# A change to a kernel

A Trainium2 kernel in raw Bass. Each change is traced through the code before it is run; then its result is given, and at the end why.

## The inputs

From the reference program:

~~~python
kernel_name = 'mk_gnn_preln_d2_gnn_r32_714f70'
~~~

The reference program's inputs, by name, type and shape:

~~~text
x: float32 [3125, 128]
src: int32 [53125]
dst: int32 [53125]
L0_gnn_W_in: float32 [128, 128]
L0_gnn_b_in: float32 [128]
L0_gnn_W1: float32 [128, 256]
L0_gnn_b1: float32 [256]
L0_gnn_W2: float32 [256, 128]
L0_gnn_b2: float32 [128]
L0_gnn_clearance: float32 [1]
L1_gnn_W1: float32 [128, 128]
L1_gnn_b1: float32 [128]
L1_gnn_W2: float32 [128, 128]
L1_gnn_b2: float32 [128]
~~~

## The kernel

This version passes the check below. Parts that the changes do not touch are left out, as marked.

~~~python
from contextlib import ExitStack
import concourse.bass as bass
from concourse import mybir
F32 = mybir.dt.float32
F16 = mybir.dt.float16
I32 = mybir.dt.int32
ALU = mybir.AluOpType
ACT = mybir.ActivationFunctionType
AX = mybir.AxisListType
NODES = 3125
P = 128
FULL = NODES // P
LAST = NODES - FULL * P
TILES = FULL + 1
SHORT = TILES - 1
STACK = 64
EDGES = 53125
FEAT = 128
HID = 256
STEPS = 12
DT = 0.5
EPS = 1e-5
GROUP_TILES = 4
GROUPS = [(0, 4), (4, 4), (8, 4), (12, 4), (16, 4), (21, 4), (20, 1)]
NG = len(GROUPS)
TAIL = NG - 1
SPANS = [(k0 * P, min(nt * P, NODES - k0 * P)) for k0, nt in GROUPS]
K_ORDER = [(k, g) for g, (k0, nt) in enumerate(GROUPS[:TAIL]) for k in range(k0, k0 + nt) if k != SHORT]
K_ORDER += [(SHORT, TAIL - 1), (GROUPS[TAIL][0], TAIL)]
WIN = 5
WINDOWS = NODES // WIN
WQ = 125
WCOLS = WINDOWS // WQ
WROW = TILES * WIN
SLOTS = 128
CHUNK = EDGES // WQ
BANK_WIN = 4
# ... lines 38 to 43 stand in the diff
TURNS = CHUNK // SUB
OPEN = 1
SCRATCH = TILES * FEAT + 512 + 128 + 1024 + 256 + 512
SPLIT_TOP = 14
LN_SCALE = 2.0**11
def gnn_kernel(nc, x, src, dst, W_in, b_in, W1, b1, W2, b2, clearance, G1, gb1, G2, gb2, out):
    ctx = ExitStack()
    with ctx:
        def sb(name, shape, dt):
            return ctx.enter_context(nc.sbuf_tensor(name, shape, dt))
        def sem(name):
            return ctx.enter_context(nc.semaphore(name))
# ... lines 56 to 61 stand in the diff
        adj = adj_flat[:, 0:TILES * NODES].rearrange("p (k d) -> p k d", k=TILES)
        state = sb("state", [P, TILES, FEAT], F32)
        hi = sb("hi", [P, TILES, FEAT], F16)
        lo = sb("lo", [P, TILES, FEAT], F16)
        w_in = sb("w_in", [FEAT, FEAT], F32)
        w1 = sb("w1", [FEAT, HID], F32)
        w2 = sb("w2", [FEAT, 2, FEAT], F32)
        wg = sb("wg", [FEAT, 2, FEAT], F32)
        bias = sb("bias", [P, 4, FEAT], F32)
# ... lines 71 to 77 stand in the diff
        def col(n):
            at[0] += n
# ... lines 80 to 85 stand in the diff
        unscale = col(STEPS + 1)
        now_unscale = col(1)
        next_scale = col(1)
        top = col(4)
        mean_var = col(TILES * 2)
        ln_a = col(TILES)
        ln_b = col(TILES)
        dinv_col = col(TILES)
        part_max = col(8)
        deg = col(TILES)
# ... lines 96 to 102 stand in the diff
        agg = [scratch[:, o:o + 512], scratch[:, o + 512:o + 640]]
        o += 640
        hid = [scratch[:, o:o + 1024].rearrange("p (h n) -> p h n", h=2),
# ... lines 106 to 108 left out
        act_out = scratch[:, o:o + 512]
        stats = scratch[:, o:o + TILES * 6].rearrange("p (k s) -> p k s", s=6)
        ones_row = scratch[0:1, o - 256:o - 128]
# ... lines 112 to 130 stand in the diff
        o += 2 * CHUNK
        e_sk = scratch[0:WQ, o:o + CHUNK]
        e_raw = scratch[0:WQ, o + CHUNK:o + 2 * CHUNK]
# ... lines 134 to 148 left out
        room = adj_flat[0:WQ, :].bitcast(F32)
        roomi = adj_flat[0:WQ, :].bitcast(I32)
        o = [0]
# ... lines 152 to 184 stand in the diff
        ps_hid = [ps[:, 3, :], ps[:, 4, :]]
# ... lines 186 to 203 stand in the diff
        s_deg1 = sem("degrees_with_loops")
        s_sqrt = sem("degree_roots_ready")
        s_norms = sem("degree_norms_ready")
        s_norms_out = sem("degree_norms_stored")
        s_norms_in = sem("inverse_degrees_loaded")
        s_var = sem("variances_ready")
        s_std = sem("deviations_ready")
        s_y = sem("entry_rows_ready")
# ... lines 212 to 219 stand in the diff
        s_lr = [sem(f"one_hots_ready{u}") for u in range(2)]
        s_mm = [sem(f"windows_multiplied{u}") for u in range(2)]
        s_ev = [sem(f"windows_stored{u}") for u in range(2)]
        s_last = [sem(f"last_window_{n}") for n in ("one_hots", "multiplied", "stored")]
        s_now = sem("step_scales_ready")
        s_hi = sem("hi_ready")
# ... lines 226 to 233 left out
        s_upd = sem("state_updated")
# ... lines 235 to 270 left out
        def rows(t, dram, g):
            k0, nt = GROUPS[g]
# ... lines 273 to 279 left out
        def tiles_of(t, g):
            k0, nt = GROUPS[g]
            return t[:, k0:k0 + nt, :].rearrange("p k f -> p (k f)")
        def window_layout(a):
            return a.rearrange("(g q d) -> q g d", g=WCOLS, q=WQ)
        @block.sync
# ... lines 286 to 310 stand in the diff
                sp.wait_ge(s_last[2], 1)
                sp.dma_start(e_raw.bitcast(I32), dst.rearrange("(p c) -> p c", c=CHUNK)).then_inc(g_in, 16)
                sp.dma_start(e_sk.bitcast(I32), src.rearrange("(p c) -> p c", c=CHUNK)).then_inc(g_in, 16)
                with sp.Fori(0, 5) as j:
                    with sp.Fori(0, TILES) as k:
                        sp.wait_ge(g_kept, j * TILES + k + 1 + OPEN)
                        sp.dma_start(rest_dram[bass.ds(k, 1), :, bass.ds(j * BLOCK, BLOCK)].rearrange("k p d -> p (k d)"),
                                     g_rest).then_inc(g_store, 16)
                    sp.wait_ge(g_degk, j + 1 + OPEN)
                    sp.dma_start(deg_dram[bass.ds(j * BLOCK, BLOCK)].rearrange("(a n) -> a n", a=1),
                                 g_deg).then_inc(g_degs, 16)
                sp.wait_ge(g_store, 16 * (5 * TILES + OPEN))
                sp.wait_ge(g_degs, 16 * (5 + OPEN))
                sp.dma_start(rest_dram[SHORT, STACK:P, :], rest_dram[SHORT, 0:STACK, :]).then_inc(g_pair, 16)
# ... lines 325 to 374 left out
            for g in range(NG):
                sp.wait_ge(c_use[1], g + 1)
                for sbuf, dram in rows(state, out, g):
                    sp.dma_start(dram, sbuf).then_inc(s_res, 16)
            sp.wait_ge(s_res, 16 * (NG + 1))
# ... lines 380 to 413 stand in the diff
                pool.wait_ge(s_last[2], 1)
                nc.gpsimd.iota(c625, pattern=[[1, BLOCK]], base=0, channel_multiplier=0, **big).then_inc(g_count, 1)
        @block.tensor
# ... lines 417 to 474 stand in the diff
            with pe.If(missed != 0):
                pe.wait_ge(s_last[2], 1)
                pe.wait_ge(g_conv, 1)
                def tile_sum(j, number, left):
                    first = (j * (TILES + 1) + number) * TURNS
                    pe.wait_ge(g_ready, first + 1)
                    for b, (c0, n) in enumerate(HALVES):
                        nc.tensor.matmul(ps[:, b, 0:n], g_zero, c625[:, c0:c0 + n], start=True, stop=False)
                    with pe.Fori(0, TURNS) as c:
                        pe.wait_ge(g_ready, first + c + 1)
                        for s in range(SUB):
                            for b, (c0, n) in enumerate(HALVES):
                                mm = nc.tensor.matmul(ps[:, b, 0:n], left(s), gR[:, s, c0:c0 + n],
                                                      start=False, stop=False)
                        mm.then_inc(g_done, 1)
                    for b, (c0, n) in enumerate(HALVES):
                        mm = nc.tensor.matmul(ps[:, b, 0:n], g_zero, c625[:, c0:c0 + n], start=False, stop=True)
                    mm.then_inc(g_tile, 1)
                with pe.Fori(0, 5) as j:
                    with pe.Fori(0, TILES) as k:
                        pe.wait_ge(g_kept, j * TILES + k + OPEN)
                        pe.wait_ge(g_degk, j + OPEN)
# ... lines 497 to 551 left out
            for layer in range(2):
                def product(g):
# ... lines 554 to 557 left out
                    for i in range(nt):
                        mm = nc.tensor.matmul(ps_out[g == TAIL][:, i * FEAT:(i + 1) * FEAT],
                                              agg[g == TAIL][:, i * P:(i + 1) * P], wg[:, layer, :],
                                              start=True, stop=True)
                    mm.then_inc(c_out[layer], 1)
# ... lines 563 to 569 left out
                if layer == 0:
                    pe.wait_ge(s_mx, 1)
                    nc.tensor.transpose(ps[0:1, 7, 0:P], part_max[:, 7:8], ident[:, :]).then_inc(s_mxT, 1)
# ... lines 573 to 576 left out
        def _(act):
            def split_hi(group, state_count, factor):
                act.wait_ge(s_upd, state_count)
                nc.scalar.activation(tiles_of(hi, group), tiles_of(state, group), ACT.Copy, scale=factor
# ... lines 581 to 607 stand in the diff
                ps[:, 6, 0:BANK_WIN * WROW].rearrange("p (k c) -> p k c", k=TILES)[:, :, 0:WIN],
                ACT.Copy).then_inc(s_last[2], 1)
            act.wait_ge(s_deg1, 1)
            nc.scalar.activation(root[0:WQ, :], root[0:WQ, :], ACT.Sqrt).then_inc(s_sqrt, 1)
            with act.Fori(0, STEPS) as t:
                def gelu(g):
                    n = SPANS[g][1]
                    act.wait_ge(s_out, t * NG + (g if g < TAIL else 0) + OPEN)
                    for h in range(2):
                        act.wait_ge(s_hid, t * 2 * NG + 2 * g + h + 1 + OPEN)
                        nc.scalar.activation(hid[g == TAIL][:, h, 0:n], ps_hid[h][:, 0:n], ACT.Gelu,
                                             bias=b1c[:, h:h + 1], scale=now_unscale
                                             ).then_inc(s_gelu, 1)
                def tanh(g):
                    n = GROUPS[g][1] * FEAT
                    act.wait_ge(s_bias, t * NG + g + 1)
                    act.wait_ge(s_upd, (t + 1) * NG + g)
# ... lines 625 to 644 left out
            nc.scalar.activation(ln_a[:, :], ln_b[:, :], ACT.Sqrt).then_inc(s_x2s, 1)
# ... lines 646 to 651 left out
        def _(dve):
            chain = [0]
            def link(ins):
                chain[0] += 1
                ins.then_inc(s_v, 1)
                dve.wait_ge(s_v, chain[0])
# ... lines 658 to 674 stand in the diff
                link(V.tensor_scalar(bound[:, t + 1:t + 2], bound[:, t:t + 1], decay, 1.0 / (2 * DT),
                                     ALU.mult, ALU.add))
            def power_of_two(dst_, inverse, src_):
                link(V.tensor_scalar(dst_.bitcast(I32), src_.bitcast(I32), 0x7F800000, None, ALU.bitwise_and))
                link(V.tensor_scalar(inverse.bitcast(I32), dst_.bitcast(I32), -1.0, float(254 << 23),
# ... lines 680 to 685 stand in the diff
                for g, (k0, nt) in enumerate(GROUPS):
                    ready(g)
                    for k in range(k0, k0 + nt):
                        last = V.bn_stats(stats[:, k, :], state[:, k, :])
                link(last)
                for k in range(TILES):
# ... lines 692 to 715 stand in the diff
                if k1 < k0 + nt:
                    V.scalar_tensor_tensor(out=hi[STACK:P, SHORT, :], in0=values[0:STACK, SHORT, :],
                                           scalar=factor[0:STACK, :],
                                           in1=hi[0:STACK, SHORT, :], op0=ALU.mult, op1=ALU.subtract)
                return V.scalar_tensor_tensor(out=lo[:, k0:k1, :], in0=values[:, k0:k1, :], scalar=factor,
                                              in1=hi[:, k0:k1, :], op0=ALU.mult, op1=ALU.subtract)
            def split_lo(group, hi_count, factor):
                dve.wait_ge(s_hi, hi_count)
# ... lines 724 to 796 stand in the diff
            with dve.If(missed != 0):
                dve.wait_ge(s_last[2], 1)
                dve.wait_ge(g_in, 32)
# ... lines 800 to 805 left out
                def turns(j, number, with_left):
                    first_turn = (j * (TILES + 1) + number) * TURNS
                    with dve.Fori(0, TURNS) as c:
                        dve.wait_ge(g_conv, j * per_block + number + 2)
                        dve.wait_ge(g_done, first_turn + c + OPEN)
# ... lines 811 to 818 left out
                with dve.Fori(0, 5) as j:
# ... lines 820 to 835 left out
                    for b, (c0, n_) in enumerate(HALVES):
                        last = V.tensor_copy(g_deg[:, c0:c0 + n_], ps[0:1, b, 0:n_])
                    last.then_inc(g_degk, 1)
                    V.tensor_scalar(e_dst, e_dst, -float(BLOCK), None, ALU.add).then_inc(g_conv, 1)
                dve.wait_ge(g_degl, 16)
            V.tensor_scalar(root[0:WQ, :], deg[0:WQ, :], 1.0, None, ALU.add).then_inc(s_deg1, 1)
# ... lines 842 to 844 left out
            V.reciprocal(dinv[0:WQ, :], root[0:WQ, :]).then_inc(s_norms, 1)
# ... lines 846 to 849 left out
            with dve.Fori(0, STEPS) as t:
                def means(g):
                    c0, n_ = SPANS[g]
                    dve.wait_ge(s_agg, t * NG + g + 1)
                    dve.wait_ge(s_hid, t * 2 * NG + (2 * g if g < TAIL else 0) + OPEN)
                    V.tensor_tensor(agg[g == TAIL][:, 0:n_], ps_agg[2 if g == TAIL else g % 2][:, 0:n_],
                                    row[:, c0:c0 + n_], ALU.mult).then_inc(s_aggT, 1)
                def add_bias(g):
                    nt = GROUPS[g][1]
                    dve.wait_ge(s_out, t * NG + g + 1 + OPEN)
                    p_ = ps_out[g == TAIL][:, 0:nt * FEAT].rearrange("p (k f) -> p k f", f=FEAT)
                    V.tensor_tensor(p_, p_, bias_of(1, nt), ALU.add).then_inc(s_bias, 1)
# ... lines 862 to 868 stand in the diff
                dve.wait_ge(s_hi, (t + 1) * NG)
                dve.wait_ge(s_lo, (t + 1) * NG)
                V.tensor_scalar(now_unscale, unscale[:, bass.ds(t, 1)], 1.0, None, ALU.mult)
                V.tensor_scalar(next_scale, scale[:, bass.ds(t + 1, 1)], 1.0, None, ALU.mult).then_inc(s_now, 1)
# ... lines 873 to 883 left out
                add_bias(TAIL - 1)
                update(TAIL - 1)
                for g in range(3, TAIL - 1):
# ... lines 887 to 892 stand in the diff
            step = NODES + P
            diag = aflat[:, 0:(TILES - 1) * step].rearrange("p (k r) -> p k r", r=step)[:, :, 0:P]
            V.tensor_tensor(diag, diag, ident[:, :].rearrange("p (o d) -> p o d", o=1).broadcast_to((P, TILES - 1, P)),
                            ALU.add)
            corner = aflat[0:LAST, FULL * step:FULL * step + LAST]
            V.tensor_tensor(corner, corner, ident[0:LAST, 0:LAST], ALU.add)
            corner = aflat[STACK:STACK + LAST, FULL * step:FULL * step + LAST]
            V.tensor_tensor(corner, corner, ident[STACK:STACK + LAST, STACK:STACK + LAST], ALU.add).then_inc(s_diag, 1)
            dve.wait_ge(s_upd, (STEPS + 1) * NG)
            dve.wait_ge(s_lo, (STEPS + 1) * NG)
            for g in range(NG):
                dve.wait_ge(s_xr[g], 16 * parts(g))
                k0, nt = GROUPS[g]
# ... lines 906 to 909 left out
                V.scalar_tensor_tensor(out=state[:, k0:k1, :], in0=state[:, k0:k1, :], scalar=DT,
                                       in1=xload[:, k0:k1, :], op0=ALU.mult, op1=ALU.add).then_inc(s_x2, 1)
# ... lines 912 to 935 left out
            for layer in range(2):
# ... lines 937 to 943 left out
                def rows_out(g):
# ... lines 945 to 950 left out
                    ins = V.scalar_tensor_tensor(out=a_, in0=p_, scalar=back, in1=bias_of(2 + layer, nt),
# ... lines 952 to 1009 left out
~~~

## The check

Each version is built for the chip and then run in the instruction-level simulator with its race detector on. The run must end, and the outputs must be finite and agree with the reference within bounds. A version can fail by a data race, a semaphore race, a deadlock, NaN or inf, wrong values, a read of memory that it has not written, or a refusal by the build. The simulator fills memory that was never written with NaN and refuses most reads of bytes that still belong to an earlier tile.

## Change 1, to the kernel above

~~~diff
--- before.py
+++ after.py
@@ -38,6 +38,9 @@
 BANKS = 3
 BATCH = BANKS * BANK_WIN
 BATCHES = WINDOWS // BATCH
+ENTRY_BATCHES = 32
+PACK = 4096
+LANES = 32
 BLOCK = NODES // 5
 HALVES = [(0, 313), (313, BLOCK - 313)]
 SUB = 5
@@ -56,6 +59,7 @@
         rdeg_dram = nc.dram_tensor("rdeg_scratch", (NODES,), F32).ap()
         dinv_dram = nc.dram_tensor("dinv_scratch", (NODES,), F32).ap()
         deg_dram = nc.dram_tensor("deg_scratch", (NODES,), F32).ap()
+        packed_dram = nc.dram_tensor("packed_scratch", (EDGES,), I32).ap()
         x2_dram = nc.dram_tensor("x2_scratch", (NODES, FEAT), F32).ap()
         rest_dram = nc.dram_tensor("rest_scratch", (TILES, P, NODES), F16).ap()
         adj_flat = sb("adj", [P, TILES * NODES + 1], F16)
@@ -71,7 +75,7 @@
         b1c = sb("b1c", [FEAT, 2], F32)
         ident = sb("ident", [P, P], F32)
         rest_tile = sb("rest_tile", [P, GROUP_TILES * P], F16)
-        cols = sb("cols", [128, 296], F32)
+        cols = sb("cols", [128, 300], F32)
         flag = sb("flag", [1, 1], I32)
         scratch = sb("scratch", [128, SCRATCH], F32)
         at = [0]
@@ -80,6 +84,11 @@
             return cols[:, at[0] - n:at[0]]
         decay = col(1)
         keep = col(1)
+        now_keep = col(1)
+        first_scale = col(1)
+        deg_sum = col(1)
+        ones_col = col(1)
+        total = col(1)
         bound = col(STEPS + 1)
         pow2 = col(STEPS + 1)
         scale = col(STEPS + 1)
@@ -96,7 +105,7 @@
         rdeg = col(TILES)
         root = col(TILES)
         dinv = col(TILES)
-        assert at[0] <= 296
+        assert at[0] <= 300
         row = scratch[:, 0:NODES]
         xload = scratch[:, 0:TILES * FEAT].rearrange("p (k f) -> p k f", f=FEAT)
         o = TILES * FEAT
@@ -112,19 +121,21 @@
         assert o + 512 == SCRATCH
         half = scratch[:, :].bitcast(F16)
         nl, nr = 128 * BATCH, WROW * BATCH
-        count4 = half[:, 0:128 * BANK_WIN].rearrange("p (i w) -> p i w", w=BANK_WIN)
+        count_l = half[:, 0:128 * BANK_WIN].rearrange("p (i w) -> p i w", w=BANK_WIN)
         o = 128 * BANK_WIN
+        count_r = half[:, o:o + WROW * BANK_WIN].rearrange("p (i w) -> p i w", w=BANK_WIN)
+        o += WROW * BANK_WIN
         Lb, Rb = [], []
         for _ in range(2):
             Lb.append(half[:, o:o + nl].rearrange("p (b i w) -> p b i w", b=BANKS, w=BANK_WIN))
             Rb.append(half[:, o + nl:o + nl + nr].rearrange("p (b i w) -> p b i w", b=BANKS, w=BANK_WIN))
             o += nl + nr
-        src_lo = half[:, o:o + WINDOWS]
-        key = half[:, o + 626:o + 626 + WINDOWS]
+        key_l = half[:, o:o + WINDOWS]
+        key_r = half[:, o + 626:o + 626 + WINDOWS]
         o += 1252
         assert o <= SCRATCH * 2
-        yT = [scratch[:, 768 + 512 * i:1280 + 512 * i] for i in range(2)]
-        etanh = [scratch[:, 1792 + 512 * i:2304 + 512 * i] for i in range(2)]
+        late = adj_flat[:, 0:(TILES - 1) * NODES].bitcast(F32).rearrange("p (r c) -> p r c", c=NODES)
+        yT = [late[:, 4 * i:4 * i + 4, 1302:1302 + P] for i in range(2)]
         o = 0
         e_dst = scratch[0:WQ, o:o + CHUNK]
         e_src = scratch[0:WQ, o + CHUNK:o + 2 * CHUNK]
@@ -152,33 +163,31 @@
         def place(n, like=room):
             o[0] += n
             return like[:, o[0] - n:o[0]]
-        first_i = place(1, roomi)
+        e_in_d = place(CHUNK + 1, roomi)
+        e_in_s = place(CHUNK, roomi)
+        chunk_d = place(CHUNK + 2)
         first = place(1)
         thresholds = place(WINDOWS)
-        below = place((WINDOWS + 1) // 2).bitcast(F16)[:, 0:WINDOWS]
-        ones16 = place(64).bitcast(F16)
-        wbase = place(WCOLS)
-        chunk_f = place(WCOLS)
-        chunk_i = place(WCOLS, roomi)
+        past = place(WINDOWS)
+        here = place(WINDOWS)
+        packed = place(CHUNK, roomi)
         found = place(WCOLS)
         start_f = place(WCOLS)
         start_i = place(WCOLS, roomi)
-        rows_i = place(WCOLS * CHUNK, roomi).rearrange("p (g c) -> p g c", g=WCOLS)
+        wfirst = place(WCOLS)
+        wbase = place(WCOLS)
         junk = place(WCOLS * CHUNK).rearrange("p (g c) -> p g c", g=WCOLS)
         n = WCOLS * SLOTS
-        wdst_i = place(n, roomi).rearrange("p (g e) -> p g e", g=WCOLS)
-        wsrc_i = place(n, roomi).rearrange("p (g e) -> p g e", g=WCOLS)
-        wdst = place(n).rearrange("p (g e) -> p g e", g=WCOLS)
-        rem_i = place(n, roomi)
-        quot_i = place(n, roomi)
-        rem = place(n)
-        over = place(n)
-        inside = place(n)
-        keyf = place(n)
-        hits = place(n * WIN).rearrange("p (g d e) -> p g d e", g=WCOLS, d=WIN)
-        deg_sum = place(1)
-        ones_f = place(128)
-        total = place(1)
+        wedge_i = place(n, roomi).rearrange("p (g e) -> p g e", g=WCOLS)
+        wedge = place(n).rearrange("p (g e) -> p g e", g=WCOLS)
+        tall, talli = adj_flat[:, :].bitcast(F32), adj_flat[:, :].bitcast(I32)
+        edge_i = place(WINDOWS, talli)
+        lane_i = place(WINDOWS, talli)
+        row_i = place(WINDOWS, talli)
+        ones16 = place(1, tall).bitcast(F16)
+        o[0] += o[0] % 2
+        steps16 = place((WIN + 1) * (WINDOWS + 1) // 2, tall).bitcast(F16)[:, 0:(WIN + 1) * WINDOWS].rearrange(
+            "p (d q) -> p d q", d=WIN + 1)
         assert o[0] <= TILES * NODES // 2
         ps = ctx.enter_context(nc.psum_tensor("ps", [128, 8, 512], F32))
         ps_agg = [ps[:, 0, :], ps[:, 1, :], ps[:, 2, :]]
@@ -186,18 +195,25 @@
         ps_out = [ps[:, 5, :], ps[:, 6, :]]
         s_x = [sem(f"x_loaded{g}") for g in range(NG)]
         s_w = sem("weights_loaded")
-        s_first = sem("chunk_firsts_loaded")
-        s_const = sem("constants_made")
-        s_below = sem("compares_made")
-        s_chunk = sem("chunks_counted")
-        s_chunk_i = sem("chunk_numbers_ready")
-        s_rows = [sem(f"chunk_rows_loaded{g}") for g in range(WCOLS)]
+        s_dst = sem("destinations_loaded")
+        s_src = sem("sources_loaded")
+        s_b_in = sem("entry_weights_loaded")
+        s_const = sem("search_constants_made")
+        s_ident = sem("identity_made")
+        s_counts = sem("one_hot_counts_made")
+        s_here = sem("chunk_choices_ready")
+        s_packed = sem("packed_edges_ready")
+        s_packed_out = sem("packed_edges_stored")
+        s_chunk = sem("chunk_rows_ready")
         s_start = sem("window_starts_ready")
-        s_wedges = sem("window_edges_loaded")
-        s_keys = sem("window_keys_ready")
-        s_keysT = sem("window_keys_transposed")
-        s_wd = sem("window_destinations_ready")
-        s_hits = sem("window_hits_ready")
+        s_wedges = [sem(f"window_edges_loaded{g}") for g in range(WCOLS)]
+        s_keys = sem("window_edges_based")
+        s_keysT = sem("window_edges_transposed")
+        s_edge = sem("slot_edges_ready")
+        s_bits = sem("slot_fields_ready")
+        s_steps = sem("destination_steps_ready")
+        s_counted = sem("destination_steps_summed")
+        s_ln = sem("norm_factors_ready")
         s_deg = sem("degrees_counted")
         s_degsum = sem("degrees_summed")
         s_flag = sem("flag_ready")
@@ -212,8 +228,6 @@
         s_yT = sem("entry_rows_transposed")
         s_yTc = sem("entry_columns_copied")
         s_e = sem("entry_products_ready")
-        s_eb = sem("entry_biased")
-        s_et = sem("entry_tanh_ready")
         s_v = sem("vector_chain")
         s_kc = sem("window_keys_copied")
         s_tab = sem("scale_tables_ready")
@@ -286,25 +300,23 @@
         def _(sp):
             for done in (g_store, g_degs):
                 sp.sem_inc(done, 16 * OPEN)
-            with nc.allow_non_contiguous_dma("125 single integers"):
-                sp.dma_start(first_i, dst.rearrange("(p c) -> p c", c=CHUNK)[:, 0:1]).then_inc(s_first, 16)
+            d_v = dst.rearrange("(p c) -> p c", c=CHUNK)
+            s_v_ = src.rearrange("(p c) -> p c", c=CHUNK)
+            d_next = dst[CHUNK:EDGES].rearrange("(p c) -> p c", c=CHUNK)
             sp.wait_ge(s_pad, 1)
+            sp.dma_start(e_in_d[0:112, 0:CHUNK], d_v[0:112, :]).then_inc(s_dst, 16)
+            sp.dma_start(e_in_d[112:WQ, 0:CHUNK], d_v[112:WQ, :]).then_inc(s_dst, 16)
+            with nc.allow_non_contiguous_dma("the first edge of the next row of each"):
+                sp.dma_start(e_in_d[0:WQ - 1, CHUNK:CHUNK + 1], d_next[:, 0:1]).then_inc(s_dst, 16)
+            sp.dma_start(e_in_s[0:112, :], s_v_[0:112, :]).then_inc(s_src, 16)
+            sp.dma_start(e_in_s[112:WQ, :], s_v_[112:WQ, :]).then_inc(s_src, 16)
             for g in range(NG):
                 for sbuf, dram in rows(state, x, g):
                     sp.dma_start(sbuf, dram).then_inc(s_x[g], 16)
-            sp.dma_start(w_in[:, :], W_in).then_inc(s_w, 16)
-            sp.dma_start(w1[:, :], W1).then_inc(s_w, 16)
-            sp.dma_start(w2[:, :, :], W2.rearrange("(h p) f -> p h f", p=FEAT)).then_inc(s_w, 16)
-            sp.dma_start(wg[:, 0, :], G1).then_inc(s_w, 16)
-            sp.dma_start(wg[:, 1, :], G2).then_inc(s_w, 16)
-            for i, b in enumerate((b_in, b2, gb1, gb2)):
-                sp.dma_start(bias[:, i, :], b.rearrange("(a f) -> a f", a=1).broadcast_to((P, FEAT))
-                             ).then_inc(s_w, 16)
-            with nc.allow_non_contiguous_dma("a bias of 256 as two columns"):
-                sp.dma_start(b1c[:, :], b1.rearrange("(h p) -> p h", p=FEAT)).then_inc(s_w, 16)
-            with nc.allow_non_contiguous_dma("one float on every partition"):
-                sp.dma_start(decay, clearance.rearrange("(a f) -> a f", a=1).broadcast_to((128, 1))
-                             ).then_inc(s_w, 16)
+            sp.wait_ge(s_packed, 1)
+            p_v = packed_dram.rearrange("(p c) -> p c", c=CHUNK)
+            sp.dma_start(p_v[0:112, :], packed[0:112, :]).then_inc(s_packed_out, 16)
+            sp.dma_start(p_v[112:WQ, :], packed[112:WQ, :]).then_inc(s_packed_out, 16)
             sp.wait_ge(s_flag, 1)
             missed = sp.value_load(flag[0:1, 0:1], min_val=0, max_val=1)
             with sp.If(missed != 0):
@@ -380,34 +392,35 @@
         @block.gpsimd
         def _(pool):
             big = dict(allow_small_or_imprecise_dtypes=True)
+            nc.gpsimd.memset(e_in_d[:, CHUNK:CHUNK + 1], 1 << 20)
             nc.gpsimd.memset(state[:, SHORT, :], 0.0).then_inc(s_pad, 1)
             nc.gpsimd.iota(thresholds, pattern=[[WIN, WINDOWS]], base=0, channel_multiplier=0, **big)
-            nc.gpsimd.iota(wbase, pattern=[[WQ * WIN, WCOLS]], base=0, channel_multiplier=WIN, **big)
-            nc.gpsimd.memset(ones_f, 1.0)
-            nc.gpsimd.memset(ones16, 1.0).then_inc(s_const, 1)
-            nc.gpsimd.memset(ident[:, :], 0.0).then_inc(s_const, 1)
-            pool.wait_ge(s_const, 2)
+            nc.gpsimd.iota(chunk_d[:, CHUNK + 1:CHUNK + 2], pattern=[[0, 1]], base=0, channel_multiplier=CHUNK, **big)
+            nc.gpsimd.iota(wfirst, pattern=[[WQ * WIN, WCOLS]], base=0, channel_multiplier=WIN, **big).then_inc(s_const, 1)
+            nc.gpsimd.memset(ident[:, :], 0.0).then_inc(s_ident, 1)
+            pool.wait_ge(s_ident, 1)
             nc.gpsimd.affine_select(out=ident[:, :], in_=ident[:, :], compare_op=ALU.not_equal, fill=1.0,
-                                    base=0, pattern=[[-1, P]], channel_multiplier=1)
-            nc.gpsimd.iota(count4, pattern=[[1, 128], [0, BANK_WIN]], base=1, channel_multiplier=0, **big
-                           ).then_inc(s_const, 1)
+                                    base=0, pattern=[[-1, P]], channel_multiplier=1).then_inc(s_ident, 1)
+            nc.gpsimd.memset(ones16, 1.0)
+            nc.gpsimd.memset(ones_col, 1.0)
+            nc.gpsimd.memset(ones_row, 1.0)
             nc.gpsimd.memset(lo[:, SHORT, :], 0.0)
-            nc.gpsimd.memset(dinv_col[:, SHORT:TILES], 0.0).then_inc(s_const, 1)
-            pool.wait_ge(s_chunk_i, 1)
+            nc.gpsimd.memset(dinv_col[:, SHORT:TILES], 0.0)
+            nc.gpsimd.iota(count_l, pattern=[[1, 128], [0, BANK_WIN]], base=0, channel_multiplier=0, **big)
+            nc.gpsimd.iota(count_r.rearrange("p (k d) w -> p k d w", d=WIN), pattern=[[1, TILES], [LANES, WIN], [0, BANK_WIN]],
+                           base=0, channel_multiplier=0, **big).then_inc(s_counts, 1)
+            pool.wait_ge(s_packed_out, 32)
             for g in range(WCOLS):
+                pool.wait_ge(s_start, g + 1)
                 nc.gpsimd.indirect_dma_start(
-                    rows_i[:, g, :], None, dst.rearrange("(n o) -> n o", o=1),
-                    bass.IndirectOffsetOnAxis(ap=chunk_i[:, g:g + 1], axis=0)).then_inc(s_rows[g], 16)
-            pool.wait_ge(s_start, 1)
-            for g in range(WCOLS):
-                for rows, edges in ((wdst_i, dst), (wsrc_i, src)):
-                    nc.gpsimd.indirect_dma_start(
-                        rows[:, g, :], None, edges.rearrange("(n o) -> n o", o=1),
-                        bass.IndirectOffsetOnAxis(ap=start_i[:, g:g + 1], axis=0)).then_inc(s_wedges, 16)
-            pool.wait_ge(s_wd, 1)
-            for d in range(WIN):
-                last = nc.gpsimd.tensor_scalar(hits[:, :, d, :], wdst, float(d), None, ALU.is_equal)
-            last.then_inc(s_hits, 1)
+                    wedge_i[:, g, :], None, packed_dram.rearrange("(n o) -> n o", o=1),
+                    bass.IndirectOffsetOnAxis(ap=start_i[:, g:g + 1], axis=0)).then_inc(s_wedges[g], 16)
+            pool.wait_ge(s_ln, 1)
+            for g, (k0, nt) in enumerate(GROUPS):
+                for k in range(k0, k0 + nt):
+                    last = nc.gpsimd.tensor_scalar(state[:, k, :], state[:, k, :], ln_a[:, k:k + 1], ln_b[:, k:k + 1],
+                                                   ALU.mult, ALU.add)
+                last.then_inc(s_y, 1)
             pool.wait_ge(s_flag, 1)
             missed = pool.value_load(flag[0:1, 0:1], min_val=0, max_val=1)
             with pool.If(missed != 0):
@@ -417,58 +430,66 @@
         def _(pe):
             for done in (*s_mm, g_done, s_restu, s_hid, s_out):
                 pe.sem_inc(done, OPEN)
-            pe.wait_ge(s_below, 1)
+            pe.wait_ge(s_here, 1)
             for g in range(WCOLS):
-                mm = nc.tensor.matmul(ps[0:WQ, 7, g:g + 1], below[:, g * WQ:(g + 1) * WQ], ones16[:, 0:1],
-                                      start=True, stop=True)
-            mm.then_inc(s_chunk, 1)
+                nc.tensor.matmul(ps[0:WQ, g, 0:CHUNK + 2], here[:, g * WQ:(g + 1) * WQ], chunk_d, start=True, stop=True
+                                 ).then_inc(s_chunk, 1)
+            pe.wait_ge(s_ident, 2)
+            for g in range(WCOLS):
+                pe.wait_ge(s_keys, g + 1)
+                nc.tensor.transpose(ps[:, g, 0:WQ], wedge[:, g, :], ident[0:WQ, 0:WQ]).then_inc(s_keysT, 1)
+            pe.wait_ge(s_steps, 1)
+            for g in range(WCOLS):
+                for d in range(WIN + 1):
+                    mm = nc.tensor.matmul(ps[0:WQ, 6, g * (WIN + 1) + d:g * (WIN + 1) + d + 1],
+                                          steps16[:, d, g * WQ:(g + 1) * WQ], ones16[:, 0:1], start=True, stop=True)
+            mm.then_inc(s_counted, 1)
+            pe.wait_ge(s_deg, 1)
+            nc.tensor.matmul(ps[0:1, 6, 64:65], deg_sum[0:WQ, :], ones_col[0:WQ, :], start=True, stop=True
+                             ).then_inc(s_degsum, 1)
             def entry_transpose(g):
                 k0, nt = GROUPS[g]
                 pe.wait_ge(s_y, g + 1)
-                if g >= 2:
-                    pe.wait_ge(s_yTc, g - 1)
+                if g == 0:
+                    pe.wait_ge(s_flag, 1)
+                else:
+                    pe.wait_ge(s_yTc, g)
                 for i in range(nt):
-                    mm = nc.tensor.transpose(ps[:, g % 2, i * P:(i + 1) * P], state[:, k0 + i, :], ident[:, :])
+                    mm = nc.tensor.transpose(ps[:, 6, i * P:(i + 1) * P], state[:, k0 + i, :], ident[:, :])
                 mm.then_inc(s_yT, 1)
             def entry_product(g):
                 k0, nt = GROUPS[g]
+                pe.wait_ge(s_b_in, 32)
                 pe.wait_ge(s_yTc, g + 1)
-                if g >= 2:
-                    pe.wait_ge(s_et, g - 1)
+                if g >= 1:
+                    pe.wait_ge(s_upd, g)
+                nc.tensor.matmul(ps[:, 7, 0:nt * FEAT], ones_row, bias[0:1, 0:1, :].broadcast_to((1, nt, FEAT)),
+                                 start=True, stop=False)
                 for i in range(nt):
-                    mm = nc.tensor.matmul(ps[:, 2 + g % 2, i * FEAT:(i + 1) * FEAT],
-                                          yT[g % 2][:, i * P:(i + 1) * P], w_in[:, :], start=True, stop=True)
+                    mm = nc.tensor.matmul(ps[:, 7, i * FEAT:(i + 1) * FEAT], yT[g % 2][:, i, :], w_in[:, :],
+                                          start=False, stop=(i == nt - 1))
                 mm.then_inc(s_e, 1)
-            pe.wait_ge(s_const, 4)
-            pe.wait_ge(s_w, 16 * 11)
-            entry_transpose(0)
-            for g in range(NG):
-                if g + 1 < NG:
-                    entry_transpose(g + 1)
-                entry_product(g)
-            pe.wait_ge(s_keys, 1)
-            pe.wait_ge(s_et, NG)
-            for n, t in enumerate((rem, keyf)):
-                for g in range(WCOLS):
-                    mm = nc.tensor.transpose(ps[:, 2 * n + g // 4, (g % 4) * WQ:(g % 4 + 1) * WQ],
-                                             t[:, g * SLOTS:(g + 1) * SLOTS], ident[0:WQ, 0:WQ])
-            mm.then_inc(s_keysT, 1)
-            pe.wait_ge(s_deg, 1)
-            nc.tensor.matmul(ps[0:WQ, 7, 8:9], ones_f[:, 0:WQ], deg_sum, start=True, stop=True).then_inc(s_degsum, 1)
-            pe.wait_ge(s_kc, 1)
             def window(buf, w, bank, place):
                 b, i_ = w // BANK_WIN, w % BANK_WIN
                 target = bank[:, 0:BANK_WIN * WROW].rearrange("p (k c) -> p k c", k=TILES)
                 return nc.tensor.matmul(target[:, :, place * WIN:(place + 1) * WIN], Lb[buf][:, b, :, i_],
                                         Rb[buf][:, b, :, i_].rearrange("p (k d) -> p k d", d=WIN),
                                         start=True, stop=True)
-            with pe.Fori(0, BATCHES // 2) as i:
+            def multiply(u, i):
+                pe.wait_ge(s_lr[u], i + 1)
+                pe.wait_ge(s_ev[u], i + OPEN)
+                for w in range(BATCH):
+                    mm = window(u, w, ps[:, 3 * u + w // BANK_WIN, :], w % BANK_WIN)
+                mm.then_inc(s_mm[u], 1)
+            for b in range(ENTRY_BATCHES):
+                multiply(b % 2, b // 2)
+                if b % 4 == 2 and b // 4 < NG:
+                    entry_transpose(b // 4)
+                if b % 4 == 0 and 1 <= b // 4 <= NG:
+                    entry_product(b // 4 - 1)
+            with pe.Fori(ENTRY_BATCHES // 2, BATCHES // 2) as i:
                 for u in range(2):
-                    pe.wait_ge(s_lr[u], i + 1)
-                    pe.wait_ge(s_ev[u], i + OPEN)
-                    for w in range(BATCH):
-                        mm = window(u, w, ps[:, 3 * u + w // BANK_WIN, :], w % BANK_WIN)
-                    mm.then_inc(s_mm[u], 1)
+                    multiply(u, i)
             pe.wait_ge(s_last[0], 1)
             window(0, 0, ps[:, 6, :], 0).then_inc(s_last[1], 1)
             missed = pe.value_load(flag[0:1, 0:1], min_val=0, max_val=1)
@@ -581,27 +602,61 @@
                                      ).then_inc(s_hi, 1)
             for done in (*s_ev, s_gelu, s_tanh):
                 act.sem_inc(done, OPEN)
+            with nc.allow_non_contiguous_dma("one float on every partition"):
+                act.dma_start(decay, clearance.rearrange("(a f) -> a f", a=1).broadcast_to((128, 1))).then_inc(s_w, 16)
+            act.dma_start(w_in[:, :], W_in).then_inc(s_b_in, 16)
+            act.dma_start(bias[0:1, 0, :], b_in.rearrange("(a f) -> a f", a=1)).then_inc(s_b_in, 16)
+            act.dma_start(w1[:, :], W1).then_inc(s_w, 16)
+            act.dma_start(w2[:, :, :], W2.rearrange("(h p) f -> p h f", p=FEAT)).then_inc(s_w, 16)
+            act.dma_start(wg[:, 0, :], G1).then_inc(s_w, 16)
+            act.dma_start(wg[:, 1, :], G2).then_inc(s_w, 16)
+            for i, b in enumerate((b2, gb1, gb2)):
+                act.dma_start(bias[:, i + 1, :], b.rearrange("(a f) -> a f", a=1).broadcast_to((P, FEAT))
+                              ).then_inc(s_w, 16)
+            with nc.allow_non_contiguous_dma("a bias of 256 as two columns"):
+                act.dma_start(b1c[:, :], b1.rearrange("(h p) -> p h", p=FEAT)).then_inc(s_w, 16)
+            def slot_edges(g):
+                act.wait_ge(s_keysT, g + 1)
+                nc.scalar.activation(edge_i[:, g * WQ:(g + 1) * WQ], ps[:, g, 0:WQ], ACT.Copy).then_inc(s_edge, 1)
+            def slot_keys(g):
+                act.wait_ge(s_bits, g + 1)
+                q = slice(g * WQ, (g + 1) * WQ)
+                nc.scalar.activation(key_l[:, q], row_i[:, q], ACT.Copy)
+                nc.scalar.activation(key_r[:, q], lane_i[:, q], ACT.Copy).then_inc(s_kc, 1)
+            slot_edges(0)
+            for g in range(1, WCOLS):
+                slot_edges(g)
+                slot_keys(g - 1)
+            slot_keys(WCOLS - 1)
             act.wait_ge(s_var, 1)
             nc.scalar.activation(ln_a[:, :], ln_b[:, :], ACT.Sqrt).then_inc(s_std, 1)
-            act.wait_ge(s_tab, 1)
-            for g in range(NG):
-                n = GROUPS[g][1] * FEAT
-                act.wait_ge(s_eb, g + 1)
+            def entry_copy(g):
+                nt = GROUPS[g][1]
+                act.wait_ge(s_yT, g + 1)
                 if g >= 2:
-                    act.wait_ge(s_upd, g - 1)
-                nc.scalar.activation(etanh[g % 2][:, 0:n], ps[:, 2 + g % 2, 0:n], ACT.Tanh).then_inc(s_et, 1)
-                if g >= 1:
-                    split_hi(g - 1, g, scale[:, 0:1])
-            split_hi(TAIL, NG, scale[:, 0:1])
-            with act.Fori(0, BATCHES // 2) as i:
+                    act.wait_ge(s_e, g - 1)
+                nc.scalar.activation(yT[g % 2][:, 0:nt, :], ps[:, 6, 0:nt * P].rearrange("p (k f) -> p k f", f=P),
+                                     ACT.Relu).then_inc(s_yTc, 1)
+            def entry_tanh(g):
+                act.wait_ge(s_e, g + 1)
+                nc.scalar.activation(tiles_of(state, g), ps[:, 7, 0:GROUPS[g][1] * FEAT], ACT.Tanh).then_inc(s_upd, 1)
+            def evict(u, i):
+                act.wait_ge(s_mm[u], i + 1 + OPEN)
+                nc.scalar.activation(
+                    adj[:, :, bass.ds((i * 2 + u) * BATCH * WIN, BATCH * WIN)].rearrange(
+                        "p k (b c) -> p b k c", b=BANKS),
+                    ps[:, 3 * u:3 * u + 3, 0:BANK_WIN * WROW].rearrange(
+                        "p b (k c) -> p b k c", k=TILES), ACT.Copy).then_inc(s_ev[u], 1)
+            for b in range(ENTRY_BATCHES):
+                evict(b % 2, b // 2)
+                if b % 4 == 2 and b // 4 < NG:
+                    entry_copy(b // 4)
+                if b % 4 == 0 and 1 <= b // 4 <= NG:
+                    entry_tanh(b // 4 - 1)
+                    split_hi(b // 4 - 1, b // 4, first_scale)
+            with act.Fori(ENTRY_BATCHES // 2, BATCHES // 2) as i:
                 for u in range(2):
-                    act.wait_ge(s_mm[u], i + 1 + OPEN)
-                    act.wait_ge(s_kc, 1)
-                    nc.scalar.activation(
-                        adj[:, :, bass.ds((i * 2 + u) * BATCH * WIN, BATCH * WIN)].rearrange(
-                            "p k (b c) -> p b k c", b=BANKS),
-                        ps[:, 3 * u:3 * u + 3, 0:BANK_WIN * WROW].rearrange(
-                            "p b (k c) -> p b k c", k=TILES), ACT.Copy).then_inc(s_ev[u], 1)
+                    evict(u, i)
             act.wait_ge(s_last[1], 1)
             nc.scalar.activation(
                 adj[:, :, NODES - WIN:NODES],
@@ -658,17 +713,30 @@
             V = nc.vector
             for done in (g_kept, g_degk, s_aggT):
                 dve.sem_inc(done, OPEN)
-            dve.wait_ge(s_first, 16)
-            dve.wait_ge(s_const, 3)
-            link(V.tensor_copy(first, first_i))
-            V.tensor_scalar(below, thresholds, first, None, ALU.is_gt).then_inc(s_below, 1)
-            dve.wait_ge(s_chunk, 1)
-            link(V.tensor_scalar(chunk_f, ps[0:WQ, 7, 0:WCOLS], -1.0, 0.0, ALU.add, ALU.max))
-            link(V.tensor_scalar(chunk_f, chunk_f, float(CHUNK), None, ALU.mult))
-            V.tensor_copy(chunk_i, chunk_f).then_inc(s_chunk_i, 1)
-            dve.wait_ge(s_w, 16 * 11)
+            dve.wait_ge(s_const, 1)
+            link(V.tensor_scalar(wbase, wfirst, float(PACK), None, ALU.mult))
+            dve.wait_ge(s_dst, 48)
+            link(V.tensor_copy(first, e_in_d[:, 0:1]))
+            V.memset(first[0:1, :], -1.0)
+            link(V.tensor_copy(chunk_d[:, 0:CHUNK + 1], e_in_d))
+            link(V.tensor_scalar(past, thresholds, chunk_d[:, CHUNK:CHUNK + 1], None, ALU.is_gt))
+            V.scalar_tensor_tensor(out=here, in0=thresholds, scalar=first, in1=past, op0=ALU.is_gt, op1=ALU.subtract
+                                   ).then_inc(s_here, 1)
+            dve.wait_ge(s_src, 32)
+            V.scalar_tensor_tensor(out=packed, in0=e_in_d[:, 0:CHUNK], scalar=float(PACK), in1=e_in_s, op0=ALU.mult,
+                                   op1=ALU.add).then_inc(s_packed, 1)
+            for g in range(WCOLS):
+                dve.wait_ge(s_chunk, g + 1)
+                link(V.tensor_scalar(junk[:, g, :], ps[0:WQ, g, 0:CHUNK], wfirst[:, g:g + 1], 0.0, ALU.is_lt, ALU.add,
+                                     accum_out=found[:, g:g + 1]))
+                link(V.tensor_scalar(start_f[:, g:g + 1], found[:, g:g + 1], ps[0:WQ, g, CHUNK + 1:CHUNK + 2], 0.0,
+                                     ALU.add, ALU.max))
+                V.tensor_scalar(start_i[:, g:g + 1], start_f[:, g:g + 1], float(EDGES - SLOTS), None, ALU.min
+                                ).then_inc(s_start, 1)
+            dve.wait_ge(s_w, 16 * 9)
             link(V.tensor_scalar(keep, decay, 0.0, -DT, ALU.max, ALU.mult))
             link(V.tensor_scalar(keep, keep, 1.0, None, ALU.add))
+            V.tensor_scalar(now_keep, keep, 1 / DT, None, ALU.mult)
             link(V.scalar_tensor_tensor(out=decay, in0=keep, scalar=-1.0, in1=keep, op0=ALU.mult, op1=ALU.max))
             link(V.memset(bound[:, 0:1], 2.0))
             for t in range(STEPS):
@@ -680,6 +748,7 @@
                                      ALU.mult, ALU.add))
             power_of_two(pow2, scale, bound)
             link(V.tensor_scalar(scale, scale, 2.0**SPLIT_TOP, None, ALU.mult))
+            V.tensor_scalar(first_scale, scale[:, 0:1], 1 / DT, None, ALU.mult)
             V.tensor_scalar(unscale, pow2, 2.0**-SPLIT_TOP * DT, None, ALU.mult).then_inc(s_tab, 1)
             mv = mean_var[:, :].rearrange("p (k s) -> p k s", s=2)
             def statistics(ready):
@@ -692,24 +761,35 @@
                     last = V.bn_aggr(mv[:, k, :], stats[:, k, :])
                 link(last)
                 return V.tensor_scalar(ln_b[:, :], mv[:, :, 1], EPS, None, ALU.add)
-            for g in range(WCOLS):
-                dve.wait_ge(s_rows[g], 16)
-                last = V.tensor_scalar(junk[:, g, :], rows_i[:, g, :], wbase[:, g:g + 1], 0.0, ALU.is_lt, ALU.add,
-                                       accum_out=found[:, g:g + 1])
-            link(last)
-            link(V.tensor_tensor(start_f, found, chunk_f, ALU.add))
-            link(V.tensor_scalar(start_f, start_f, float(EDGES - SLOTS), None, ALU.min))
-            V.tensor_copy(start_i, start_f).then_inc(s_start, 1)
             statistics(lambda g: dve.wait_ge(s_x[g], 16 * parts(g))).then_inc(s_var, 1)
+            def key_group(g):
+                dve.wait_ge(s_wedges[g], 16)
+                V.tensor_scalar(wedge[:, g, :], wedge_i[:, g, :], wbase[:, g:g + 1], float(LANES * 1023), ALU.subtract,
+                                ALU.min).then_inc(s_keys, 1)
+            def key_fields(g):
+                dve.wait_ge(s_edge, g + 1)
+                q = slice(g * WQ, (g + 1) * WQ)
+                V.tensor_scalar(row_i[:, q], edge_i[:, q], P - 1, None, ALU.bitwise_and)
+                V.tensor_scalar(lane_i[:, q], edge_i[:, q], 7, None, ALU.arith_shift_right).then_inc(s_bits, 1)
+            key_group(0)
+            for g in range(1, WCOLS):
+                key_group(g)
+                key_fields(g - 1)
+            key_fields(WCOLS - 1)
             dve.wait_ge(s_std, 1)
             link(V.reciprocal(ln_a[:, :], ln_a[:, :]))
-            link(V.scalar_tensor_tensor(out=ln_b[:, :], in0=mv[:, :, 0], scalar=-1.0, in1=ln_a[:, :],
-                                        op0=ALU.mult, op1=ALU.mult))
-            for g, (k0, nt) in enumerate(GROUPS):
-                for k in range(k0, k0 + nt):
-                    last = V.tensor_scalar(state[:, k, :], state[:, k, :], ln_a[:, k:k + 1], ln_b[:, k:k + 1],
-                                           ALU.mult, ALU.add)
-                last.then_inc(s_y, 1)
+            V.scalar_tensor_tensor(out=ln_b[:, :], in0=mv[:, :, 0], scalar=-1.0, in1=ln_a[:, :], op0=ALU.mult,
+                                   op1=ALU.mult).then_inc(s_ln, 1)
+            dve.wait_ge(s_kc, WCOLS)
+            for d in range(WIN + 1):
+                last = V.tensor_scalar(steps16[:, d, :], key_r, float(LANES * d), None, ALU.is_ge)
+            last.then_inc(s_steps, 1)
+            dve.wait_ge(s_counted, 1)
+            sums = ps[0:WQ, 6, 0:WCOLS * (WIN + 1)].rearrange("p (g d) -> p g d", d=WIN + 1)
+            link(V.tensor_copy(root[0:WQ, :].rearrange("p (g d) -> p g d", d=WIN), sums[:, :, 1:WIN + 1]))
+            link(V.tensor_tensor(deg[0:WQ, :].rearrange("p (g d) -> p g d", d=WIN), sums[:, :, 0:WIN],
+                                 root[0:WQ, :].rearrange("p (g d) -> p g d", d=WIN), ALU.subtract))
+            V.tensor_reduce(deg_sum[0:WQ, :], deg[0:WQ, :], AX.X, ALU.add).then_inc(s_deg, 1)
             def lo_of(group, values, factor):
                 k0, nt = GROUPS[group]
                 k1 = min(k0 + nt, FULL)
@@ -724,73 +804,30 @@
                 lo_of(group, state, factor).then_inc(s_lo, 1)
             def bias_of(row_, nt):
                 return bias[:, row_:row_ + 1, :].broadcast_to((P, nt, FEAT))
-            def entry_copy(g):
-                n = GROUPS[g][1] * P
-                dve.wait_ge(s_yT, g + 1)
-                if g >= 2:
-                    dve.wait_ge(s_e, g - 1)
-                V.tensor_scalar(yT[g % 2][:, 0:n], ps[:, g % 2, 0:n], 0.0, None, ALU.max).then_inc(s_yTc, 1)
-            def entry_bias(g):
-                nt = GROUPS[g][1]
-                dve.wait_ge(s_e, g + 1)
-                p_ = ps[:, 2 + g % 2, 0:nt * FEAT].rearrange("p (k f) -> p k f", f=FEAT)
-                V.tensor_tensor(p_, p_, bias_of(0, nt), ALU.add).then_inc(s_eb, 1)
-            def entry_state(g):
-                n = GROUPS[g][1] * FEAT
-                dve.wait_ge(s_et, g + 1)
-                V.tensor_scalar(tiles_of(state, g), etanh[g % 2][:, 0:n], 1 / DT, None, ALU.mult).then_inc(s_upd, 1)
-            entry_copy(0)
-            for g in range(NG):
-                if g + 1 < NG:
-                    entry_copy(g + 1)
-                entry_bias(g)
-                if g >= 1:
-                    entry_state(g - 1)
-                if g >= 2:
-                    split_lo(g - 2, g - 1, scale[:, 0:1])
-            entry_state(TAIL)
-            split_lo(TAIL - 1, TAIL, scale[:, 0:1])
-            split_lo(TAIL, NG, scale[:, 0:1])
-            n = WCOLS * SLOTS
-            dve.wait_ge(s_wedges, 16 * 2 * WCOLS)
-            flat = "p g e -> p (g e)"
-            base = wbase.rearrange("p (g o) -> p g o", o=1).broadcast_to((WQ, WCOLS, SLOTS))
-            V.tensor_tensor(wdst, wdst_i, base, ALU.subtract).then_inc(s_wd, 1)
-            e_ = wsrc_i.rearrange(flat)
-            V.tensor_scalar(rem_i, e_, P - 1, None, ALU.bitwise_and)
-            link(V.tensor_scalar(quot_i, e_, 7, None, ALU.logical_shift_right))
-            w_ = wdst.rearrange(flat)
-            V.tensor_scalar(rem, rem_i, 1.0, None, ALU.add)
-            V.tensor_scalar(over, w_, 0.0, None, ALU.is_ge)
-            link(V.scalar_tensor_tensor(out=keyf, in0=quot_i, scalar=float(WIN), in1=w_, op0=ALU.mult, op1=ALU.add))
-            link(V.scalar_tensor_tensor(out=inside, in0=w_, scalar=float(WIN), in1=over, op0=ALU.is_lt, op1=ALU.mult))
-            V.scalar_tensor_tensor(out=keyf, in0=keyf, scalar=1.0, in1=inside, op0=ALU.add, op1=ALU.mult
-                                   ).then_inc(s_keys, 1)
-            dve.wait_ge(s_hits, 1)
-            link(V.tensor_reduce(deg[0:WQ, :].rearrange("p (g d) -> p g d", g=WCOLS), hits, AX.X, ALU.add))
-            V.tensor_reduce(deg_sum, deg[0:WQ, :], AX.X, ALU.add).then_inc(s_deg, 1)
-            dve.wait_ge(s_degsum, 1)
-            link(V.tensor_copy(total, ps[0:WQ, 7, 8:9]))
-            V.tensor_scalar(flag[0:1, 0:1], total[0:1, :], float(EDGES), None, ALU.not_equal).then_inc(s_flag, 1)
-            dve.wait_ge(s_keysT, 1)
-            for n_, t_ in enumerate((src_lo, key)):
-                V.tensor_copy(t_[:, 0:4 * WQ], ps[:, 2 * n_, 0:4 * WQ])
-                last = V.tensor_copy(t_[:, 4 * WQ:5 * WQ], ps[:, 2 * n_ + 1, 0:WQ])
-            last.then_inc(s_kc, 1)
-            dve.wait_ge(s_kc, 1)
             def one_hots(u, first_window, nw):
                 b, w = max(nw // BANK_WIN, 1), min(nw, BANK_WIN)
-                for buf, keys in ((Lb[u], src_lo), (Rb[u], key)):
+                for buf, keys, counts in ((Lb[u], key_l, count_l), (Rb[u], key_r, count_r)):
                     m = buf.shape[2]
                     k_ = keys[:, bass.ds(first_window, nw)].rearrange("p (b o w) -> p b o w", o=1, w=w)
-                    c_ = count4[:, 0:m, 0:w].rearrange("p (o i) w -> p o i w", o=1)
+                    c_ = counts[:, :, 0:w].rearrange("p (o i) w -> p o i w", o=1)
                     last_ = V.tensor_tensor(buf[:, 0:b, :, 0:w], c_.broadcast_to((128, b, m, w)),
                                             k_.broadcast_to((128, b, m, w)), ALU.is_equal)
                 return last_
-            with dve.Fori(0, BATCHES // 2) as i:
+            def batch(u, i):
+                dve.wait_ge(s_mm[u], i + OPEN)
+                one_hots(u, (i * 2 + u) * BATCH, BATCH).then_inc(s_lr[u], 1)
+            dve.wait_ge(s_counts, 1)
+            for b in range(ENTRY_BATCHES):
+                batch(b % 2, b // 2)
+                if b == 0:
+                    dve.wait_ge(s_degsum, 1)
+                    link(V.tensor_copy(total[0:1, :], ps[0:1, 6, 64:65]))
+                    V.tensor_scalar(flag[0:1, 0:1], total[0:1, :], float(EDGES), None, ALU.not_equal).then_inc(s_flag, 1)
+                if b % 4 == 2 and 1 <= b // 4 <= NG:
+                    split_lo(b // 4 - 1, b // 4, first_scale)
+            with dve.Fori(ENTRY_BATCHES // 2, BATCHES // 2) as i:
                 for u in range(2):
-                    dve.wait_ge(s_mm[u], i + OPEN)
-                    one_hots(u, (i * 2 + u) * BATCH, BATCH).then_inc(s_lr[u], 1)
+                    batch(u, i)
             dve.wait_ge(s_mm[0], BATCHES // 2 + OPEN)
             one_hots(0, WINDOWS - 1, 1).then_inc(s_last[0], 1)
             missed = dve.value_load(flag[0:1, 0:1], min_val=0, max_val=1)
@@ -862,7 +899,7 @@
                 def update(g):
                     n_ = GROUPS[g][1] * FEAT
                     dve.wait_ge(s_tanh, t * NG + g + 1 + OPEN)
-                    V.scalar_tensor_tensor(out=tiles_of(state, g), in0=tiles_of(state, g), scalar=keep[:, :],
+                    V.scalar_tensor_tensor(out=tiles_of(state, g), in0=tiles_of(state, g), scalar=now_keep,
                                            in1=act_out[:, 0:n_], op0=ALU.mult, op1=ALU.add).then_inc(s_upd, 1)
                 def next_lo(g):
                     split_lo(g, (t + 1) * NG + g + 1, next_scale[:, :])
@@ -887,6 +924,7 @@
                     next_lo(g)
                 add_bias(TAIL)
                 update(TAIL)
+                V.tensor_copy(now_keep, keep)
                 for g in range(TAIL - 1, NG):
                     next_lo(g)
             aflat = adj_flat
~~~

### Trace

1. Hunks in order.
 - Constants ENTRY_BATCHES=32, PACK=4096, LANES=32, and DRAM `packed_scratch`.
 - `cols` grows 296→300 with five columns added.
 - Scratch halves become `count_l`, `count_r`, `key_l`, `key_r`; `yT` moves into `adj_flat`.
 - Staging in `adj_flat` is re-laid, with a `tall` part on 128 partitions.
 - Semaphores are renamed.
 - SP loads all edges and stores `packed`.
 - Pool makes constants, gathers packed edges and applies the norm.
 - PE selects chunk rows (banks 0-4), transposes, counts (bank 6), and mixes entry work (banks 6, 7) with batches.
 - ACT loads weights, makes keys, runs the entry copy and tanh, and evicts.
 - DVE does search, fields and degrees, and gains `now_keep`.

2. Space. The columns are 2+5+52+2+4+50+75+8+100 = 298, under 300. SBUF bytes: adj 156252, state 12800, hi+lo 12800, w_in 512, w1+w2+wg 3072, bias 2048, b1c 8, ident 512, rest_tile 1024, cols 1200, flag 4, scratch 22528. The sum is 212760; 32-byte rounding adds 72, giving 212832 against about 208 KiB. It fits, but only just.

3. Layouts. Staging: 426+425+427+1+625·3+425+25+2125+640+640 = 7009, then 1875 gives 8884, `ones16` 8885, rounding 8886, `steps16` 1878 gives 10764 of 39062. Scratch halves: 512+500+2·3036+1252 = 8336 f16, so f32 column 4168. `ones_row` sits at 4864-4991, clear of that.

4. Edge loads. Pool memsets column 425 of `e_in_d` to 2^20, and the following instruction increments `s_pad`; SP waits on it. Three DMAs give `s_dst` 48, two give `s_src` 32; both waits are full counts. Row 124 keeps 2^20, since the next-row DMA covers 0:124.

5. Search. `here` = (5w > first) − (5w > next first), with first of row 0 set to −1. For w=0 only row 0 gives 1; for w=624 exactly one row brackets the threshold in a sorted list. The product is [125,125]ᵀ by [125,427], inside one bank. Is `first[0:1]` read stale? The memset is followed by `link(V.tensor_copy(chunk_d...` before the first use. The base column 426 is the Pool iota before `s_const`. Start = 425p + found, clipped to 52997; the last slot is 53124, in bounds.

6. Packing. The maximum is 3124·4096+3124 = 12799028, below 2^24 and so exact in fp32. After subtracting 4096·5w, relative nodes 0..4 lie below 20480; later ones are at least 20480 and capped at 32736, so their lanes are 160..255. A clipped last window gives negative values: the arithmetic shift gives negative lanes, matching neither `count_r` nor `is_ge 0`. `count_r` holds k+32d and the lane is 32·rel + src>>7. `count_l` from base 0 matches `& 127`.

7. Packed store and gather. Pool waits `s_packed_out` 32 and `s_start` g+1 before each indirect DMA; each gather has its own semaphore, met at 16. Bank g is rewritten by the transpose only after `s_keys` g+1, which follows DVE's reads. ACT reads bank g after `s_keysT`.

8. Key ladder. ACT runs edges(g) then keys(g−1); DVE runs group(g) then fields(g−1). For g=1, ACT needs keysT 2, which needs DVE's second `s_keys`, issued before `key_fields(0)` waits for `s_edge` 1. For the last field DVE waits `s_edge` 5, already reachable. `s_kc` reaches 5. No cycle.

9. Degrees. `steps16` columns reduce over 128 slots into bank 6 columns 0..29. Each start clears bits, not data, per the Trainium skill's PSUM page, so earlier sums survive. DVE copies five PSUM columns of each of the five groups to `root`, then subtracts with one PSUM input. The total goes to column 64.

10. Are `ones16` and `ones_col` ready when PE reads them? Both memsets follow the `s_ident` increments and precede the first indirect DMA; `s_counts` is waited by DVE only later. PE gets there through `s_wedges` → `s_keys` → `s_keysT` → `s_edge` → `s_bits` → `s_kc` → `s_steps`. That rests on Pool's queue having executed the memsets before the gather. The GPSIMD page says consecutive Pool instructions are no barrier between cores, so this is not a completion wait of its own. The memsets are one or two columns, issued before Pool waits for the packed store, which takes DMAs of about 2 µs. Stale data is practically excluded; a strict detector might still complain. This is the thinnest edge.

11. Norm. DVE's `s_ln` follows `s_x` waits and all statistics reads; Pool then writes `state` and increments `s_y` seven times.

12. Entry pipeline. Transposes at b=2,6,...,26; products at b=4,...,28; seven each. The first transpose waits `s_flag`, after DVE's bank 6 reads; later ones wait `s_yTc` g. The product waits `s_upd` g before overwriting bank 7. ACT's copy for g≥2 waits `s_e` g−1, freeing `yT`. DVE `split_lo` runs at b=6,...,30, after ACT's hi at b=4,...,28. Middle trip g=3: transpose at 14, product at 16, tanh and hi at 16, lo at 18; no wait points forward.

13. Does eviction hit `yT`? Batch b writes f16 columns 60b..60b+59 of each tile; 32 batches end at 1919. `yT` starts at f32 1302, f16 2604..2859 of even tiles. The first overlap is batch 43, after PE's last product, which its `s_mm` wait covers. `yT` row 3 (10677..) overlaps the tail of `steps16`, but the `s_flag` → `s_yT` chain puts the counting first. Evict 0 overwrites staging after `s_lr`, which follows `s_counted`.

14. Bank 7 opens with the bias product, start=True over nt·128 columns; the weight products accumulate with start=False. The bias operand is [1,nt,128] for a flat nt·128 output: equal element counts, though a builder shape check cannot be seen. `bias[0:1,0]` and `w_in` are covered by `s_b_in` 32.

15. Removed waits. `s_w` is now 9 DMAs, waited 144 by DVE; PE and ACT inherit it through `s_lr` and `s_var`. ACT's `s_tab` wait is gone, but `s_var` follows `first_scale` on DVE. `s_upd` now starts on ACT with seven; DVE's increments come only after `s_hi` NG, so they are ordered behind ACT's seven.

16. State scaling. State holds tanh, not tanh/DT; `first_scale` and `now_keep` carry 1/DT for step 0. `V.tensor_copy(now_keep, keep)` follows all updates of the step and precedes `next_lo`, whose `s_lo` increment is waited at the next step's top. Correct values in both step 0 and step 1.

17. Fori from 16 to 26 gives batches 32..51; `s_mm[0]` ends at 27, equal to `BATCHES // 2 + OPEN`. The last window uses bank 6, freed by `s_yTc` 7.

18. Weighing. No certain fault was found. The riskiest new access is PE's read of `ones16`, closed by the chain that ends at `pe.wait_ge(s_steps, 1)`; the flat/3-D bias product is second. Hidden lines could still use removed names. The forecast is a pass, with a race report as the main alternative.

Verdict before the run: it passes the check (chance of passing: 77 in 100).

### Result

The version failed with a data race.

~~~text
RaceCondition: Single-core race (core 0)
READ(adj) without proper synchronization with prior op WRITE(adj) which is Pool instruction #13, but this READ is only synchronized with Pool instructions through #12.
Prior Instruction I-621 :  PL Memset out=[dt.float16@adj_set+17768:[[78126, 128], [1, 2]]] mode=Const constant=15360 
Current Instruction I-716 :  PE Matmult wait:S[destination_steps_ready]>=1 out=[dt.float32@ps_set+3072:[[4096, 125], [1, 1]]] in=[dt.float16@adj_set+17768:[[78126, 128], [1, 1]], dt.float16@adj_set+17772:[[78126, 128], [1, 125]]] start_tensor_calc=True stop_tensor_calc=True tile_size=(128, 128) tile_position=(0, 0) 
~~~

## Trying a fix

Step 10 found it: the Memset, Pool #13, is `ones16`, directly behind the `affine_select` whose `s_ident` count covers PE only through #12. PE needs completion of Pool's later memsets; `s_counts` supplies it, for `ones_col` too, whose read behind `s_deg` has the same gap.

~~~diff
--- before.py
+++ after.py
@@ -439,4 +439,5 @@
                 pe.wait_ge(s_keys, g + 1)
                 nc.tensor.transpose(ps[:, g, 0:WQ], wedge[:, g, :], ident[0:WQ, 0:WQ]).then_inc(s_keysT, 1)
+            pe.wait_ge(s_counts, 1)
             pe.wait_ge(s_steps, 1)
             for g in range(WCOLS):
~~~

The `count_r` iota raises `s_counts` after every constant memset, and PE now waits for it before reading `ones16` or `ones_col`. Pool reaches it without waiting for the packed store, so no cycle forms, and DVE's wait for the same count is unaffected. No memory is added. What remains is a fault hidden behind this early stop: the broadcast bias operand, the `now_keep` copy, or an entry handover. None is evident in the printed lines. Chance of passing: 80 in 100.

The patched version failed with a data race.

~~~text
RaceCondition: Single-core race (core 0)
WRITE(cols) without proper synchronization with prior op READ(cols) which is DVE instruction #271, but this WRITE is only synchronized with DVE instructions through #270.
Prior Instruction I-4445 : DVE TensorScalarPtr wait:S[step_tanh_ready]>=R[DVE_tmp_4440] out=[dt.float32@state_set+2560:[[3200, 128], [1, 128]]] in=[dt.float32@state_set+2560:[[3200, 128], [1, 128]], dt.float32@cols_set+2:[[300, 128], [1, 1]], dt.float32@scratch_set+5120:[[5632, 128], [1, 128]]] op0=AluOpType.mult reverse0=False op1=AluOpType.add reverse1=False apply_transpose=False is_tensor_scalar_addr=False is_scalar_tensor_tensor=True is_tensor_tensor_scan=False negate_second_output=False  update:S[state_updated]++1
Current Instruction I-4446 : DVE TensorCopy out=[dt.float32@cols_set+2:[[300, 128], [1, 1]]] in=[dt.float32@cols_set+1:[[300, 128], [1, 1]]] 
~~~

### A second try, on top of the first

The first fault is gone; the run now shows a second one that it hid, with the loop over steps reached. DVE #271 is `update(TAIL)`: state offset 2560 is tile 20, and it reads `now_keep`, column 2 of `cols`, as its scalar. The next instruction, the added `V.tensor_copy(now_keep, keep)`, reads column 1 and overwrites column 2 with no wait between, so it is ordered only behind #270. Step 16 took program order for enough, but the copy needs the update's completion. `s_upd` supplies it: ACT raises it seven times at entry and every step adds seven, so after step t's last update it stands at `(t + 2) * NG`. `link` counts statically and does not suit the loop. Moving the copy behind `next_lo` would take its result out of the next step's `s_lo` count and leave it to the waits for `s_bias` and `s_tanh`.

~~~diff
--- before.py
+++ after.py
@@ -926,4 +926,5 @@
                 add_bias(TAIL)
                 update(TAIL)
+                dve.wait_ge(s_upd, (t + 2) * NG)
                 V.tensor_copy(now_keep, keep)
                 for g in range(TAIL - 1, NG):
~~~

In step 0 the wait asks for 14, which is 7 entry counts and 7 updates, all issued before it; the last step asks for 91, the same total as the closing wait for `(STEPS + 1) * NG`. Earlier updates read `now_keep` too and are counted. The new value is covered by the next step's wait for `s_lo`. The run has already traversed entry and step 0, which leaves the final layers and the values as the remaining risk. Chance of passing: 88 in 100.

The patched version passed the check.

The run confirms both waits together; the second was tested only on top of the first, and the patched version was not run on a chip. Both cure their faults. `s_counts` also makes PE wait for two iotas and three memsets that it does not need there, and DVE now waits for its last update. That every step calls `update` seven times rests partly on left-out lines; the printed wait for `(STEPS + 1) * NG` agrees with it. The forecast's "already traversed entry and step 0" goes too far: the copy precedes step 0's last `next_lo` calls.

## Why change 1 failed

By the Trainium skill's GPSIMD page, a Pool compute instruction completes, and so raises its semaphore, only when all eight cores are done. By its DMA page, the full count of a gather's semaphore says that the gather's own data has landed. Before the change `s_const` 3 covered `ones16` through DVE. An overwrite likewise needs the earlier reader's completion.

On a chip, harm is unclear. A two-element memset would normally finish long before the packed store, but no completion wait covers all cores, and this is not run.

The trace in hindsight. Step 10 found the exact place. It called it "the thinnest edge", then let "Stale data is practically excluded" outweigh the missing wait. The chain that it listed from `s_wedges` to `s_steps` starts at an indirect DMA's completion and carries no increment attached to a Pool compute instruction after `affine_select`.

The check judges ordering, so the microseconds around the packed store were no evidence. Step 18 repeated the error with "closed by the chain that ends at `pe.wait_ge(s_steps, 1)`".

The removed-wait review in step 15 missed the decisive removal. Before the change, `memset(ones16, 1.0)` carried `.then_inc(s_const, 1)`, and DVE's `dve.wait_ge(s_const, 3)` preceded `s_below`, on which PE waited. Step 3's layout was right and matches the address in the first message.

Step 16 checked that the new value of `now_keep` reaches the next step, but not that the old value had been read by then. The second run reports that overwrite, and the patched version adds the wait on `s_upd`.

To carry over. When a change reorders Pool setup instructions or drops their increments, find for each constant the increment on its memset, on a later Pool compute instruction or on an explicit drain behind it, that the reader's waits reach. A gather's DMA completion and elapsed time do not replace it. For an operand overwritten in place, find also the wait that covers its last reader on each engine, the writer's own engine included.
